# A change to a kernel

A Trainium2 kernel in raw Bass. Each change is traced through the code before it is run; then its result is given, and at the end why.

## The inputs

From the reference program:

~~~python
kernel_name = 'mk_decoder_postln_d1_seqx_r4_8301c0'
~~~

The reference program's inputs, by name, type and shape:

~~~text
x: float32 [2, 1024, 256]
ctx_1024: float32 [2, 77, 256]
mask_SxS2_bf1: bool [1024, 77]
L0_attn_w_qkv: float32 [256, 768]
L0_attn_w_proj: float32 [256, 256]
L0_xattn_Wq: float32 [256, 256]
L0_xattn_bq: float32 [256]
L0_xattn_Wk: float32 [256, 256]
L0_xattn_bk: float32 [256]
L0_xattn_Wv: float32 [256, 256]
L0_xattn_bv: float32 [256]
L0_xattn_Wo: float32 [256, 256]
L0_xattn_bo: float32 [256]
L0_ffn_w1_w: float32 [1024, 256]
L0_ffn_w1_s: float32 [1024]
L0_ffn_w2_w: float32 [1024, 256]
L0_ffn_w2_s: float32 [1024]
L0_ffn_h1_w: float32 [1024, 1024]
L0_ffn_h1_s: float32 [1024]
L0_ffn_h2_w: float32 [1024, 1024]
L0_ffn_h2_s: float32 [1024]
L0_ffn_w3_w: float32 [256, 1024]
L0_ffn_w3_s: float32 [256]
~~~

## The kernel

This version passes the check below. Parts that the changes do not touch are left out, as marked.

~~~python
from contextlib import ExitStack
import numpy as np
import concourse.bass as bass
from concourse import mybir
F32 = mybir.dt.float32
F32R = mybir.dt.float32r
BF16 = mybir.dt.bfloat16
U8 = mybir.dt.uint8
U32 = mybir.dt.uint32
I32 = mybir.dt.int32
ALU = mybir.AluOpType
ACT = mybir.ActivationFunctionType
AXX = mybir.AxisListType.X
P = 128
BATCH, T, D, H, HID, CTX = 2, 1024, 256, 16, 1024, 77
DH = D // H
NT = T // P
KD = D // P
KH = HID // P
NP = H // 2
NG = H // 4
SLOT = 64
MROW = 3 * DH
VW = DH + 1
VROW = H * VW + 16
CP = CTX + 1
CHUNK = 512
NC = T // CHUNK
SCALE = DH ** -0.5
EPS = 1e-5
NEG = -3.0e38
V_LAG = 5
QKBUF = 5
FW = [KD * HID, KD * HID, KH * HID, KH * HID, KH * D]
FO = [sum(FW[:i]) for i in range(6)]
PIECES = 16
PW = FO[5] // PIECES
LOWBITS = 0xFFF
UNITS = [(hh, qt, half) for qt in range(NT) for half in range(1 + qt // 4) for hh in (1, 0)]
NU = len(UNITS)
STEPS = [(g, c, kb) for g in range(NG) for c in range(NC) for kb in range(4 * c + 4)]
LAST = len(STEPS)
NS = LAST // NG
CHUNKS = [(g, c) for g, c, kb in STEPS if kb == 0]
CHUNK_END = [1 + max(s for s in range(LAST) if STEPS[s][:2] == gc) for gc in CHUNKS]
def on_diagonal(s):
    return STEPS[s][2] >= 4 * STEPS[s][1]
def pair_base(p):
    return NS * (p // 2) - (7 if p % 2 == 0 else 1)
def stage_step(p):
    return pair_base(p) - 13
def turn_step(p, i):
    return pair_base(p) - 12 + i
def max_step(p, u):
    return pair_base(p) - 8 + u // 4
def rows_step(p):
    return pair_base(p) - 2
def y_step(n):
    return CHUNK_END[n] + 1
FIRST_STEP = stage_step(0)
FINAL_STEP = y_step(2 * NG - 1)
SHARED = 6
def check_steps(n):
    first = max_step(NP - 1, NU - 1) + 1
    return first + n * (LAST - first) // PIECES
def norm_step(t):
    return (y_step(2 * NG - 2) if t < NT // 2 else FINAL_STEP - NT // 2) + 1 + t
ROUNDS = []
for _s in range(FIRST_STEP, FINAL_STEP + 1):
# ... lines 70 to 72 left out
    if _s == 0:
        EARLY = len(ROUNDS)
ROUND_AT = {r: n for n, r in enumerate(ROUNDS)}
XSTAGE, XTURN, XMAX, XROWS = 9, 8, 7, 6
XLAST = NC * NG
XROUNDS = []
for _s in range(-XSTAGE, XLAST + 2):
# ... lines 80 to 82 left out
    if _s == 0:
        XEARLY = len(XROUNDS)
XROUND_AT = {r: n for n, r in enumerate(XROUNDS)}
XUNITS = [(0, 3), (3, 3), (6, 2)]
XSHARED = 3 * XMAX
XNORM = NG + 2
FFN_STEP = XNORM + NT // 2 + 3
FFN_BANKS = 6
def norm_bank(k, what, t):
    if k == 0:
        if t < NT // 2:
            return {"yt": 0, "proj": 1, "xt": 0, "q": 1}[what]
        return {"yt": 0, "proj": 2, "xt": 4, "q": 6}[what] + t % 2
    return {"yt": 0, "proj": 1, "xt": 0}[what] + (6 if t >= NT // 2 else 0)
def norm_stages(k, s):
    first = [XNORM + t if k else norm_step(t) for t in range(NT)]
    lags = {"yt": 0, "proj": 1, "xt": 3} | ({} if k else {"q": 4})
    return [(what, t) for what, lag in lags.items() for t in range(NT) if first[t] + lag == s]
def bank_before(k, what, t):
    uses = [u for s in range(norm_step(NT - 1) + 5) for u in norm_stages(k, s)]
    uses = [u for u in uses[:uses.index((what, t))] if norm_bank(k, *u) == norm_bank(k, what, t)]
    return uses[-1] if uses else None
def decoder_layer(nc, a):
    with ExitStack() as ctx:
        def sb(name, shape, dt):
            return ctx.enter_context(nc.sbuf_tensor(name, shape, dt))
        ffn_w = sb("ffn_w", [P, FO[5]], F32)
        w_qkv = sb("w_qkv", [P, KD, 3 * D], F32)
        w_proj = sb("w_proj", [P, KD, D], F32)
        w_q = sb("w_q", [P, KD, D], F32)
        w_o = sb("w_o", [P, KD, D], F32)
        bias_q = sb("bias_q", [P, D], F32)
        bias_k = sb("bias_k", [P, D], F32)
        bias_v = sb("bias_v", [P, D], F32)
        bias_o = sb("bias_o", [P, D], F32)
        scale_w3 = sb("scale_w3", [P, D], F32)
        scales = sb("scales", [P, 4, KH], F32)
        cos_t = sb("cos_t", [P, NT, DH], F32)
        sin_t = sb("sin_t", [P, NT, DH], F32)
        ident = sb("ident", [P, P], F32)
        ident_bf = sb("ident_bf", [P, P], BF16)
        causal_bf = sb("causal_bf", [P, P], BF16)
        ones = sb("ones", [P, 1], F32)
        minus_half = sb("minus_half", [P, 1], F32)
        xmask_bias = sb("xmask_bias", [P, NT, CP], BF16)
        xmask_t = sb("xmask_t", [P, T], BF16)
        kx_t = sb("kx_t", [P, NP, 2 * CP], F32R)
        vx = sb("vx", [P, VROW], F32)
        tok = sb("tok", [P, NT, D], F32)
        low_bits = sb("low_bits", [P, PW], U32)
        low_max = sb("low_max", [P, 1], F32)
        low_any = sb("low_any", [1, 1], I32)
        max_raw = sb("max_raw", [P, 2, 2, 2, NT], F32)
        max_split = sb("max_split", [P, 2, 2, 2, NT], F32R)
        max_rows = sb("max_rows", [32, 2, P], F32R)
        recip = sb("recip", [P, 16], F32)
        stats = sb("stats", [P, 2, 6], F32)
        mean_var = sb("mean_var", [P, 2, 2], F32)
        var_eps = sb("var_eps", [P, 2, 1], F32)
        rstd = sb("rstd", [P, 2, 1], F32)
        arena = (nc.sbuf_base + 31) // 32 * 32
        def at(name, shape, dt, offset):
            return nc.alloc_sbuf_tensor_at(name, shape, dt, offset=arena + offset)
        O_V, O_QK, O_STAGE, O_T = 0, 9216, 25600, 33792
        O_P = O_T + QKBUF * 8192
        O_Y = O_P + 16384
        v_sb = at("v_sb", [P, NT, VROW], F32, O_V)
        qk_tok = at("qk_tok", [P, 2, NP, NT, 2 * DH], F32, O_QK)
        x_tok = at("x_tok", [P, NT, D], F32, O_T + 3 * 8192)
        stage = [at(f"stage_{n}", [P, NT * 2, 4, DH], F32R, O_STAGE + 4096 * i)
                 for i, n in enumerate("qk")]
        turned = [[at(f"{n}_t{b}", [P, T], F32R, O_T + 8192 * b + 4096 * i) for i, n in enumerate("qk")]
                  for b in range(QKBUF)]
        x_t = at("x_t", [P, KD, T], F32, O_T + 8192 * (QKBUF - 1))
# ... lines 157 to 160 left out
        w_kv = at("w_kv", [P, 2, KD, D], F32, O_P + 8192)
        ctx_t = at("ctx_t", [P, KD, CTX], F32, O_P + 12288)
        kx_tok = at("kx_tok", [P, NP, 2, DH], F32, O_P + 13312)
        y_t = [at(f"y_t{i}", [P, KD, P], F32, O_T + 4 * 8192 + 1024 * i) for i in range(2)]
# ... lines 165 to 168 left out
        xmask_t_u8 = at("xmask_t_u8", [CTX, T], U8, O_T + 4096)
        x_hl = [at(f"x_{n}", [P, KD, T], F32R, 8192 * i) for i, n in enumerate(("hi", "lo"))]
        hid = [[at(f"hid{b}_{n}", [P, KH, CHUNK], F32R, 25600 + 32768 * b + 16384 * i)
                for i, n in enumerate(("hi", "lo"))] for b in range(2)]
        act_raw = [at(f"act_raw{i}", [P, CHUNK], F32, 16384 + 2048 * i) for i in range(3)]
        silu_sb = at("silu_sb", [P, CHUNK], F32, 22528)
        resid_f = [at(f"resid_f{i}", [P, D], F32, O_Y + 1024 * i) for i in range(2)]
        bank = [ctx.enter_context(nc.psum_tensor(f"bank{i}", [P, CHUNK], F32)) for i in range(8)]
        def sem(name):
            return ctx.enter_context(nc.semaphore(name))
        w_in, mask_in, ffn_scratch_in, ffn_in = sem("w_in"), sem("mask_in"), sem("ffn_scratch_in"), sem("ffn_in")
        qkv_in, ctx_in, rope_in = sem("qkv_in"), sem("ctx_in"), sem("rope_in")
        set_pool, set_dve = sem("set_pool"), sem("set_dve")
        out_done = sem("out_done")
        names = """next_in x_in filled qk_mm v_mm rope_mul rope_add v_evac
# ... lines 184 to 186 left out
            check_op flag_mm flag_set
            yt_mm yt_evac proj_mm ln_add ln_stats ln_aggr ln_eps ln_rstd ln_done xt_mm xt_evac
            q_mm q_add bo_add x_lo
            xstage_hi xstage_lo xround_mm xturn_evac xrows_evac xrows_in0 xrows_in1 xy_norm
            xmax_mm xmax_red xmax_op xscore_mm xexp_done xmask_dve xmask_pool xav_done xy_evac
            ffn_mm ffn_act ffn_gate act_hi act_lo ffn_out""".split()
        S = {n: sem(n) for n in names}
        first, last = S[names[0]].num, S[names[-1]].num
        assert last - first == len(names) - 1
        def load_tokens(sp, b, arrived):
            sp.dma_start(x_t[:], a["x_t"][bass.ds(b, 1)].rearrange("o (k p) t -> p (o k) t", p=P)).then_inc(arrived, 16)
        def load_context(sp, b, arrived):
            sp.dma_start(ctx_t[:], a["ctx_t"][bass.ds(b, 1)].rearrange("o (k p) t -> p (o k) t", p=P)).then_inc(arrived, 16)
            for i, n in enumerate(("w_k", "w_v")):
                sp.dma_start(w_kv[:, i], a[n].rearrange("(k p) n -> p k n", p=P)).then_inc(arrived, 16)
        with nc.Block() as block:
            @block.sync
            def _(sp):
                sp.dma_start(xmask_u8[:], a["mask"].rearrange("(t p) k -> p t k", p=P)).then_inc(mask_in, 16)
                sp.dma_start(xmask_t_u8[:], a["mask_t"]).then_inc(mask_in, 16)
                load_tokens(sp, 0, qkv_in)
                sp.dma_start(w_qkv[:], a["w_qkv"].rearrange("(k p) n -> p k n", p=P)).then_inc(qkv_in, 16)
                sp.dma_start(cos_t[:], a["cos"]).then_inc(rope_in, 16)
                sp.dma_start(sin_t[:], a["sin"]).then_inc(rope_in, 16)
                load_context(sp, 0, ctx_in)
            @block.gpsimd
            def _(pool):
                pool.memset(ident[:], 0.0).then_inc(set_pool, 1)
                pool.memset(ident_bf[:], 0.0).then_inc(set_pool, 1)
                pool.memset(causal_bf[:], 0.0).then_inc(set_pool, 1)
                pool.memset(ones[:], 1.0).then_inc(set_pool, 1)
                pool.memset(minus_half[:], -0.5).then_inc(set_pool, 1)
                pool.memset(kx_t[:].bitcast(F32), 0.0).then_inc(set_pool, 1)
                pool.memset(vx[:], 1.0).then_inc(set_pool, 1)
                pool.wait_ge(set_pool, 7)
                for m in (ident, ident_bf):
                    pool.affine_select(out=m[:], in_=m[:], compare_op=ALU.not_equal, fill=1.0, base=0,
                                       pattern=[[-1, P]], channel_multiplier=1).then_inc(set_pool, 1)
                pool.affine_select(out=causal_bf[:], in_=causal_bf[:], compare_op=ALU.is_ge, fill=NEG, base=0,
                                   pattern=[[-1, P]], channel_multiplier=1).then_inc(set_pool, 1)
            @block.vector
            def _(dve):
                dve.memset(xmask_bias[:], 0.0).then_inc(set_dve, 1)
                dve.wait_ge(mask_in, 32)
                dve.wait_ge(set_dve, 1)
                dve.tensor_scalar(xmask_bias[:, :, 0:CTX], xmask_u8[:], 1.0, -NEG, ALU.subtract,
                                  ALU.mult).then_inc(set_dve, 1)
                dve.tensor_copy(xmask_t[0:CTX], xmask_t_u8[:]).then_inc(set_dve, 1)
        shared = dict(
            a=a, act_raw=act_raw, bank=bank, bias_k=bias_k, bias_o=bias_o, bias_q=bias_q, bias_v=bias_v,
            causal_bf=causal_bf, cos_t=cos_t, ctx_in=ctx_in, ctx_t=ctx_t, ffn_in=ffn_in,
            ffn_scratch_in=ffn_scratch_in, ffn_w=ffn_w, hid=hid, ident=ident, ident_bf=ident_bf, kx_t=kx_t,
            kx_tok=kx_tok, load_context=load_context, load_tokens=load_tokens, low_any=low_any,
            low_bits=low_bits, low_max=low_max, max_raw=max_raw, max_rows=max_rows, max_split=max_split,
            mean_var=mean_var, minus_half=minus_half, ones=ones, out_done=out_done, prob=prob, qk_tok=qk_tok,
            qkv_in=qkv_in, qx_t=qx_t, recip=recip, resid=resid, resid_f=resid_f, rope_a=rope_a, rope_b=rope_b,
            rope_in=rope_in, rstd=rstd, scale_w3=scale_w3, scales=scales, set_dve=set_dve, set_pool=set_pool,
            silu_sb=silu_sb, sin_t=sin_t, stage=stage, stats=stats, tok=tok, turned=turned, v_sb=v_sb,
            var_eps=var_eps, vx=vx, w_in=w_in, w_kv=w_kv, w_o=w_o, w_proj=w_proj, w_q=w_q, w_qkv=w_qkv,
            x1_t=x1_t, x_hl=x_hl, x_t=x_t, x_tok=x_tok, xmask_bias=xmask_bias, xmask_t=xmask_t, y_sb=y_sb,
            y_t=y_t)
        with nc.Fori(0, BATCH) as b:
            with nc.Block() as block:
                build_sequence(nc, block, b, shared, S)
            nc.all_engine_barrier(sems_to_clear=range(first, last + 1))
        nc.sync.wait_ge(out_done, 16 * NT * BATCH)
def build_sequence(nc, block, b, L, S):
    a = L["a"]
    bank, ident, tok, turned, stage, prob = (L[k] for k in ("bank", "ident", "tok", "turned", "stage", "prob"))
    x_t, qk_tok, x_tok, v_sb, y_sb, kx_t, vx = (L[k] for k in ("x_t", "qk_tok", "x_tok", "v_sb", "y_sb", "kx_t", "vx"))
    w_kv, ctx_t, kx_tok = L["w_kv"], L["ctx_t"], L["kx_tok"]
    max_raw, max_split, max_rows, recip = L["max_raw"], L["max_split"], L["max_rows"], L["recip"]
    y_t, x1_t, resid, resid_f, qx_t = L["y_t"], L["x1_t"], L["resid"], L["resid_f"], L["qx_t"]
    x_hl, hid, act_raw, silu_sb, ffn_w, scales = (L[k] for k in ("x_hl", "hid", "act_raw", "silu_sb", "ffn_w", "scales"))
    stats, mean_var, var_eps, rstd = L["stats"], L["mean_var"], L["var_eps"], L["rstd"]
    low_bits, low_max, low_any = L["low_bits"], L["low_max"], L["low_any"]
    qkv_in, rope_in, ctx_in, out_done, w_in, ffn_in, ffn_scratch_in, set_pool, set_dve = (L[k] for k in ("qkv_in", "rope_in", "ctx_in", "out_done", "w_in", "ffn_in", "ffn_scratch_in", "set_pool", "set_dve"))
    A_BANK, S_BANK, Y_BANK, R_BANK = bank[0:2], bank[2:6], bank[6], bank[7]
    def round_bank(n, early):
        return Y_BANK if n < early and n % 2 else R_BANK
    def qkt(p, which):
        return turned[p % QKBUF][which]
    def unit_bank(n):
        return bank[n % SHARED] if n < 2 * NU else A_BANK[n % 2]
    def x_unit_bank(n):
        return bank[n % SHARED] if n < XSHARED else A_BANK[n % 2]
    def v_window(v, h):
        return v[:, VW * h:VW * h + 32]
    def consumer(rounds, n, prefix):
        kind = rounds[n][0]
        count = sum(r[0] == kind for r in rounds[:n + 1])
        name = {"turn": "turn_evac", "rows": "rows_evac", "y": "y_norm"}[kind]
        return S[prefix + name], count * (2 if kind == "y" else 1)
    def w_view(i, dtype):
        n = D if i == 4 else HID
        v = ffn_w[:, FO[i]:FO[i + 1]]
        return (v if dtype is F32 else v.bitcast(dtype)).rearrange("p (k n) -> p k n", n=n)
    @block.sync
    def _(sp):
        with sp.If(b == 0):
            for dst, name in ((L["bias_k"], "bk"), (L["bias_v"], "bv"), (L["bias_q"], "bq"), (L["bias_o"], "bo"), (L["scale_w3"], "s3")):
                sp.dma_start(dst[:], a[name].rearrange("(o n) -> o n", o=1).to_broadcast([P, D])).then_inc(w_in, 16)
            for name in ("w_proj", "w_q", "w_o"):
                sp.dma_start(L[name][:], a[name].rearrange("(k p) n -> p k n", p=P)).then_inc(w_in, 16)
            sp.dma_start(scales[:], a["scales"]).then_inc(w_in, 16)
            for name in ("w1", "w2", "h1", "h2", "w3"):
                sp.dma_start(a["scratch_" + name], a[name]).then_inc(ffn_scratch_in, 16)
        for i in range(1, BATCH):
            with sp.If(b == i):
                sp.wait_ge(out_done, 16 * NT * i)
        for p in range(NP):
            if p == 2:
                with sp.If(b == 0):
                    sp.wait_ge(ffn_scratch_in, 16 * 5)
                    for i, name in enumerate(("w1", "w2", "h1", "h2", "w3")):
                        sp.dma_start(w_view(i, F32), a["scratch_" + name].rearrange("(k p) n -> p k n", p=P)).then_inc(ffn_in, 16)
            if p == 6:
                sp.wait_ge(S["score_mm"], 4 * NS * 2)
                sp.dma_start(x_tok[:], a["x"][bass.ds(b, 1)].rearrange("o (t p) n -> p (o t) n", p=P)).then_inc(S["x_in"], 16)
            sp.wait_ge(S["rows_evac"], p + 1)
            sp.wait_ge(S["turn_evac"], 4 * p + 4)
            sp.wait_ge(S["max_mm"], NU * (p + 1))
            for hh in range(2):
                for r in range(2):
                    q0 = 16 * hh + 8 * r
                    row = SLOT * hh + MROW + r
                    sp.dma_start(qkt(p, 0)[row:row + 1, :].bitcast(F32), max_rows[q0:q0 + 8, p % 2, :].bitcast(F32)).then_inc(S[f"rows_in{p % 2}"], 16)
        for p in range(NP):
            sp.wait_ge(S["xrows_evac"], p + 1)
            sp.wait_ge(S["xturn_evac"], 2 * p + 2)
            sp.wait_ge(S["xmax_mm"], 3 * (p + 1))
            for hh in range(2):
                for r in range(2):
                    q0 = 16 * hh + 8 * r
                    row = SLOT * hh + MROW + r
                    sp.dma_start(qx_t[p][row:row + 1, :].bitcast(F32), max_rows[q0:q0 + 8, p % 2, :].bitcast(F32)).then_inc(S[f"xrows_in{p % 2}"], 16)
        with sp.If(b < BATCH - 1):
            sp.wait_ge(S["ffn_mm"], 36 * NC - 4)
            following = nc.s_assert_within(b + 1, 1, BATCH - 1, skip_runtime_bounds_check_because="the branch is taken below the last sequence alone")
            L["load_tokens"](sp, following, S["next_in"])
            L["load_context"](sp, following, S["next_in"])
            sp.wait_ge(S["next_in"], 16 * 4)
        for t in range(NT):
            sp.wait_ge(S["ln_done"], 2 * NT + t + 1)
            sp.dma_start(a["out"][bass.ds(b, 1)].rearrange("o (t p) n -> p (o t) n", p=P)[:, t, :], tok[:, t, :]
                         ).then_inc(out_done, 16)
    @block.tensor
    def _(pe):
        mm = pe.matmul
        def project_qk(t):
            if t >= 2:
                pe.wait_ge(S["rope_mul"], 3 * (t - 1))
            for k in range(KD):
                i = mm(bank[2 + t % 2][:], x_t[:, k, P * t:P * (t + 1)], L["w_qkv"][:, k, 0:2 * D], start=k == 0, stop=k == KD - 1)
            i.then_inc(S["qk_mm"], 1)
        def project_v(t):
            if t >= 2:
                pe.wait_ge(S["v_evac"], t - 1)
            for k in range(KD):
                i = mm(bank[4 + t % 2][:, 0:D], x_t[:, k, P * t:P * (t + 1)], L["w_qkv"][:, k, 2 * D:3 * D], start=k == 0, stop=k == KD - 1)
            i.then_inc(S["v_mm"], 1)
        def project_ctx():
            for i in range(2):
                for k in range(KD):
                    m = mm(bank[i][0:CTX, 0:D], ctx_t[:, k], w_kv[:, i, k], start=k == 0, stop=k == KD - 1)
                m.then_inc(S["ctx_mm"], 1)
        def turn_ctx(j):
            if j == 0:
                pe.wait_ge(S["ctx_stage"], 3)
            for q in range(4):
                m = pe.transpose(bank[j][:, P * q:P * q + CTX], ctx_pair(4 * j + q), ident[0:CTX, 0:CTX])
            m.then_inc(S["ctx_turn"], 1)
        def ctx_pair(p):
            return stage[1][0:CTX, 2 * p:2 * p + 2].rearrange("p h a e -> p (h a e)").bitcast(F32)
        def use_round(rounds, at, key, prefix):
            n, early = at[key], XEARLY if prefix else EARLY
            if n >= 1 and n >= early:
                pe.wait_ge(*consumer(rounds, n - 1, prefix))
            if 2 <= n <= early:
                pe.wait_ge(*consumer(rounds, n - 2, prefix))
            return round_bank(n, early)
        def values_bank_free(rounds, early, prefix):
            pe.wait_ge(*consumer(rounds, early - 1, prefix))
            pe.wait_ge(*consumer(rounds, early - 2, prefix))
        def turn(p, i):
            if i == 0:
                pe.wait_ge(S["stage_hi"], 2 * (p + 1))
                pe.wait_ge(S["stage_lo"], 2 * (p + 1))
            out = use_round(ROUNDS, ROUND_AT, ("turn", p, i), "")
            st = stage[i // 2][:].bitcast(F32)
            for q in range(4):
                t = 4 * (i % 2) + q
                m = pe.transpose(out[:, P * q:P * (q + 1)], st[:, 2 * t:2 * t + 2].rearrange("p h a e -> p (h a e)"), ident[:])
            m.then_inc(S["round_mm"], 1)
        def max_unit(p, u):
            n = NU * p + u
            if u == 0:
                pe.wait_ge(S["turn_evac"], 4 * (p + 1))
            ahead = SHARED if p < 2 else 2
            if n >= ahead:
                pe.wait_ge(S["max_red"], n - ahead + 1)
            hh, qt, half = UNITS[u]
            k0, k1 = CHUNK * half, min(CHUNK * (half + 1), P * (qt + 1))
            out, r = unit_bank(n), slice(SLOT * hh, SLOT * (hh + 1))
            diagonal = k1 == P * (qt + 1)
            m = mm(out[:, 0:k1 - k0], qkt(p, 0)[r, P * qt:P * (qt + 1)], qkt(p, 1)[r, k0:k1], start=True, stop=not diagonal)
            if diagonal:
                m = mm(out[:, k1 - k0 - P:k1 - k0], L["ident_bf"][:], L["causal_bf"][:], start=False, stop=True)
            m.then_inc(S["max_mm"], 1)
        def rows(p):
            pe.wait_ge(S["max_op"], 3 * (p + 1))
            out = use_round(ROUNDS, ROUND_AT, ("rows", p, 0), "")
            src = max_split[:, p % 2].rearrange("p h r t -> p (h r t)").bitcast(F32)
            pe.transpose(out[0:32, 0:P], src, ident[:]).then_inc(S["round_mm"], 1)
        def y_turn(n):
            pe.wait_ge(S["y_evac"], n + 1)
            use_round(ROUNDS, ROUND_AT, ("y", n, 0), "")
            for i in range(4):
                m = pe.transpose(R_BANK[:, P * i:P * (i + 1)], y_sb[:, P * i:P * (i + 1)], ident[:])
            m.then_inc(S["round_mm"], 1)
        def score(s, j):
            g, c, kb = STEPS[s]
            if s % NS == 0 and j == 0:
                pe.wait_ge(S["rows_in0"], 64 * (g + 1))
                pe.wait_ge(S["rows_in1"], 64 * (g + 1))
            q0 = max(0, kb - 4 * c) * P
            if s:
                pe.wait_ge(S["exp_done"], 4 * (s - 1) + j + 1)
            elif j == 0:
                pe.wait_ge(S["max_red"], 2 * NU)
            p, r = 2 * g + j // 2, slice(SLOT * (j % 2), SLOT * (j % 2 + 1))
            mm(S_BANK[j][:, 0:CHUNK - q0], qkt(p, 1)[r, P * kb:P * (kb + 1)],
               qkt(p, 0)[r, CHUNK * c + q0:CHUNK * (c + 1)], start=True, stop=True).then_inc(S["score_mm"], 1)
        def values(s):
            g, c, kb = STEPS[s]
            pe.wait_ge(S["exp_done"], 4 * s + 4)
            diag = max(0, kb - 4 * c) if kb >= 4 * c else 0
# ... lines 424 to 431 left out
            for j in range(4):
                m = mm(Y_BANK[32 * j:32 * (j + 1), q0:CHUNK], v_window(v_sb[:, kb], 4 * g + j),
                       prob[4 * (s % 2) + j][:, 0:CHUNK - q0], start=kb == 0, stop=kb == 4 * c + 3)
            m.then_inc(S["av_done"], 1)
        def norm_out(k, what, t):
            before = bank_before(k, what, t)
            if before:
                n = NT * k + before[1] + 1
                pe.wait_ge(S[{"yt": "yt_evac", "proj": "ln_add", "xt": "xt_evac", "q": "q_add"}[before[0]]], n)
                if k and before[0] == "xt":
                    pe.wait_ge(S["x_lo"], before[1] + 1)
            return bank[norm_bank(k, what, t)]
# ... lines 444 to 454 left out
        def project_out(k, t):
            pe.wait_ge(S["yt_evac"], NT * k + t + 1)
            out = norm_out(k, "proj", t)
            for i in range(KD):
                m = mm(out[:, 0:D], y_t[t % 2][:, i], L["w_o" if k else "w_proj"][:, i], start=i == 0, stop=i == KD - 1)
            m.then_inc(S["proj_mm"], 1)
        def x_to_features(k, t):
            pe.wait_ge(S["ln_done"], NT * k + t + 1)
            out = norm_out(k, "xt", t)
            for i in range(KD):
                m = pe.transpose(out[:, P * i:P * (i + 1)], tok[:, t, P * i:P * (i + 1)], ident[:])
            m.then_inc(S["xt_mm"], 1)
        def project_q(t):
            pe.wait_ge(S["xt_evac"], t + 1)
            out = norm_out(0, "q", t)
            if t == NT // 2:
                pe.wait_ge(S["y_evac"], 2 * NG)
            for i in range(KD):
                m = mm(out[:, 0:D], x1_t[t % 2][:, i], L["w_q"][:, i], start=i == 0, stop=i == KD - 1)
            m.then_inc(S["q_mm"], 1)
        def norm_products(k, s, which):
            for what, t in norm_stages(k, s):
                if what == "yt" and what in which:
                    y_to_features(k, t)
                if what == "proj" and what in which:
                    project_out(k, t)
                if what == "xt" and what in which:
                    x_to_features(k, t)
                if what == "q" and what in which:
                    project_q(t)
        def x_turn(p, i):
            if i == 0:
                pe.wait_ge(S["xstage_lo"], p + 1)
                pe.wait_ge(S["xstage_hi"], p + 1)
            out = use_round(XROUNDS, XROUND_AT, ("turn", p, i), "x")
            st = stage[0][:].bitcast(F32)
            for q in range(4):
                t = 4 * i + q
                m = pe.transpose(out[:, P * q:P * (q + 1)], st[:, 2 * t:2 * t + 2].rearrange("p h a e -> p (h a e)"), ident[:])
            m.then_inc(S["xround_mm"], 1)
        def x_max(p, u):
# ... lines 496 to 503 left out
            mask = L["xmask_bias"][:, t0:t0 + nt].unsqueeze(2).to_broadcast([P, nt, 2, CP])
            mm(out.rearrange("p (t h k) -> p t h k", h=2, k=CP), L["ident_bf"][:], mask, start=True, stop=False)
            for i in range(nt):
                t = t0 + i
                m = mm(out[:, 2 * CP * i:2 * CP * (i + 1)], qx_t[p][:, P * t:P * (t + 1)], kx_t[:, p], start=False, stop=i == nt - 1)
            m.then_inc(S["xmax_mm"], 1)
        def x_rows(p):
            pe.wait_ge(S["xmax_op"], 2 * (p + 1))
            out = use_round(XROUNDS, XROUND_AT, ("rows", p, 0), "x")
            src = max_split[:, p % 2].rearrange("p h r t -> p (h r t)").bitcast(F32)
            pe.transpose(out[0:32, 0:P], src, ident[:]).then_inc(S["xround_mm"], 1)
        def x_scores(s):
# ... lines 516 to 521 left out
            for j in range(4):
                if s:
                    pe.wait_ge(S["xexp_done"], 4 * (s - 1) + j + 1)
                p, hh = 2 * g + j // 2, j % 2
                r = slice(SLOT * hh, SLOT * (hh + 1))
                mm(S_BANK[j][0:CTX, :], kx_t[r, p, CP * hh:CP * hh + CTX],
                   qx_t[p][r, CHUNK * c:CHUNK * (c + 1)], start=True, stop=True).then_inc(S["xscore_mm"], 1)
        def x_values(s):
            g = s % NG
# ... lines 531 to 536 left out
            for j in range(4):
                m = mm(Y_BANK[32 * j:32 * (j + 1), :], v_window(vx[0:CTX], 4 * g + j),
                       prob[4 * (s % 2) + j][0:CTX, :], start=True, stop=True)
            m.then_inc(S["xav_done"], 1)
        def x_y_turn(n):
            pe.wait_ge(S["xy_evac"], n + 1)
            use_round(XROUNDS, XROUND_AT, ("y", n, 0), "x")
            for i in range(4):
                m = pe.transpose(R_BANK[:, P * i:P * (i + 1)], y_sb[:, P * i:P * (i + 1)], ident[:])
            m.then_inc(S["xround_mm"], 1)
# ... lines 547 to 559 left out
        def ffn(exact):
            dt = F32R if exact else F32
            def view(ap):
                return ap if exact else ap.bitcast(F32)
            for c in range(NC):
                tokens = slice(CHUNK * c, CHUNK * (c + 1))
                pe.wait_ge(S["xt_evac"], NT + 4 * (c + 1))
                pe.wait_ge(S["x_lo"], 4 * (c + 1))
                for m in range(KH):
                    for i in range(2):
# ... lines 570 to 572 left out
                        for k in range(KD):
                            for part in range(2):
                                o = mm(out[:], w_view(i, dt)[:, k, P * m:P * (m + 1)], view(x_hl[part][:, k, tokens]),
                                       start=k + part == 0, stop=(k, part) == (KD - 1, 1))
                        o.then_inc(S["ffn_mm"], 1)
                    if c == 0:
                        norm_products(1, FFN_STEP + m, ("yt", "proj", "xt"))
                for layer in range(2):
                    src = hid[layer]
                    for m in range(KH):
                        n = 16 + 8 * layer + m
                        group_free(c, n)
                        out = bank[(36 * c + n) % FFN_BANKS]
                        for k in range(KH):
                            if m == 0:
                                pe.wait_ge(S["act_hi"], 24 * c + 8 * layer + k + 1)
                                pe.wait_ge(S["act_lo"], 24 * c + 8 * layer + k + 1)
                            for part in range(2):
                                o = mm(out[:], w_view(2 + layer, dt)[:, k, P * m:P * (m + 1)], view(src[part][:, k]),
                                       start=k + part == 0, stop=(k, part) == (KH - 1, 1))
                        o.then_inc(S["ffn_mm"], 1)
                for i in range(4):
                    n = 32 + i
                    group_free(c, n)
                    out = bank[(36 * c + n) % FFN_BANKS]
                    for k in range(KH):
                        if i == 0:
                            pe.wait_ge(S["act_hi"], 24 * c + 16 + k + 1)
                            pe.wait_ge(S["act_lo"], 24 * c + 16 + k + 1)
                        for part in range(2):
                            o = mm(out[:, 0:D], view(hid[0][part][:, k, P * i:P * (i + 1)]), w_view(4, dt)[:, k],
                                   start=k + part == 0, stop=(k, part) == (KH - 1, 1))
                    o.then_inc(S["ffn_mm"], 1)
        pe.wait_ge(set_pool, 10)
        pe.wait_ge(set_dve, 3)
        pe.wait_ge(qkv_in, 16 * 2)
        for t in range(NT + V_LAG):
            if t < NT:
                project_qk(t)
            if t >= V_LAG:
                project_v(t - V_LAG)
            if t == 1:
                pe.wait_ge(ctx_in, 16 * 3)
                project_ctx()
            if t == 5:
                turn_ctx(0)
            if t == 6:
                turn_ctx(1)
        pe.wait_ge(S["v_evac"], NT)
        pe.wait_ge(S["rope_mul"], 3 * NT)
        pe.wait_ge(S["ctx_evac"], 4)
        pe.wait_ge(w_in, 16 * 9)
        for s in range(FIRST_STEP, norm_step(NT - 1) + 5):
            units = [(p, u) for p in range(NP) for u in range(NU) if max_step(p, u) == s]
            for j in range(4):
                if 0 <= s < LAST:
                    score(s, j)
                for unit in units[j:j + 1]:
                    max_unit(*unit)
                for kind, i, k in ROUNDS:
                    if kind == "turn" and j == 1 and turn_step(i, k) == s:
                        turn(i, k)
                    if kind == "rows" and j == 1 and rows_step(i) == s:
# ... lines 636 to 642 left out
        with pe.If(b == 0):
            pe.wait_ge(S["check_op"], PIECES + 3)
            pe.wait_ge(S["q_add"], NT)
            mm(S_BANK[3][0:1, 0:1], low_max[:], L["ones"][:], start=True, stop=True).then_inc(S["flag_mm"], 1)
        pe.wait_ge(S["q_add"], NT)
        for s in range(-XSTAGE, FFN_STEP):
# ... lines 649 to 666 left out
            norm_products(1, s, ("yt", "proj", "xt"))
        pe.wait_ge(ffn_in, 16 * 5)
        with pe.register("low_bits_any") as found:
            pe.reg_load(found, low_any[0:1, 0:1])
            with pe.If_eq(found, 0):
                ffn(exact=True)
            with pe.If_ne(found, 0):
                ffn(exact=False)
    @block.scalar
    def _(act):
        def evac_round(rounds, at, key, prefix, out, name, rows=P, columns=CHUNK):
            act.wait_ge(S[prefix + "round_mm"], at[key] + 1)
            src = round_bank(at[key], XEARLY if prefix else EARLY)[0:rows, 0:columns]
            act.activation(out, src, ACT.Copy).then_inc(S[prefix + name], 1)
        def v_evac(t):
            act.wait_ge(S["v_mm"], t + 1)
            if t == 0:
                act.wait_ge(S["filled"], 3)
            act.activation(v_sb[:, t, 0:H * VW].rearrange("p (h w) -> p h w", w=VW)[:, :, 0:DH],
                           bank[4 + t % 2][:, 0:D].rearrange("p (h e) -> p h e", e=DH), ACT.Copy).then_inc(S["v_evac"], 1)
        def ctx_evac(j):
            act.wait_ge(S["ctx_turn"], j + 1)
            for hh in range(2):
                r = slice(SLOT * hh, SLOT * (hh + 1))
                act.activation(kx_t[r, 4 * j:4 * j + 4, CP * hh:CP * hh + CTX],
                               bank[j][r].rearrange("p (q k) -> p q k", k=P)[:, :, 0:CTX], ACT.Copy).then_inc(S["ctx_evac"], 1)
        def turn_evac(p, i):
            if p >= QKBUF:
                act.wait_ge(S["score_mm"], 4 * NS * ((p - QKBUF) // 2 + 1))
            c = CHUNK * (i % 2)
            evac_round(ROUNDS, ROUND_AT, ("turn", p, i), "", qkt(p, i // 2)[:, c:c + CHUNK], "turn_evac")
        def rows_evac(p):
            if p >= 2:
                act.wait_ge(S[f"rows_in{p % 2}"], 64 * (p // 2))
            evac_round(ROUNDS, ROUND_AT, ("rows", p, 0), "", max_rows[:, p % 2], "rows_evac", 32, P)
        def exps(s, heads):
            g, c, kb = STEPS[s]
            n = CHUNK - max(0, kb - 4 * c) * P
            if s >= 2 and heads[0] == 0:
                act.wait_ge(S["av_done"], s - 1)
            for j in heads:
                act.wait_ge(S["score_mm"], 4 * s + j + 1)
                act.activation(prob[4 * (s % 2) + j][:, 0:n], S_BANK[j][:, 0:n], ACT.Exp, scale=SCALE).then_inc(S["exp_done"], 1)
        def yt_evac(k, t):
            n = NT * k + t
            act.wait_ge(S["yt_mm"], n + 1)
            if n >= 2:
                act.wait_ge(S["proj_mm"], n - 1)
            else:
                act.wait_ge(S["score_mm"], 4 * NS * (NG - 1))
            act.activation(y_t[t % 2][:], bank[norm_bank(k, "yt", t)][:, 0:D].rearrange("p (k n) -> p k n", k=KD), ACT.Copy).then_inc(S["yt_evac"], 1)
        def xt_evac(k, t):
            act.wait_ge(S["xt_mm"], NT * k + t + 1)
            if k == 0 and t >= 2:
                act.wait_ge(S["q_mm"], t - 1)
            out = x_hl[0][:, :, P * t:P * (t + 1)] if k else x1_t[t % 2][:]
            act.activation(out, bank[norm_bank(k, "xt", t)][:, 0:D].rearrange("p (k n) -> p k n", k=KD), ACT.Copy).then_inc(S["xt_evac"], 1)
        def norm_evacs(k, s):
            for what, t in norm_stages(k, s):
                if what == "yt":
                    yt_evac(k, t)
                if what == "xt":
                    xt_evac(k, t)
        def x_exps(s):
            if s >= 2:
                act.wait_ge(S["xav_done"], s - 1)
            for j in range(4):
                act.wait_ge(S["xscore_mm"], 4 * s + j + 1)
                act.activation(prob[4 * (s % 2) + j][0:CTX], S_BANK[j][0:CTX, :], ACT.Exp, scale=SCALE).then_inc(S["xexp_done"], 1)
        act.wait_ge(set_pool, 10)
        for t in range(NT):
            v_evac(t)
            if t == 5:
                ctx_evac(0)
            if t == 6:
                ctx_evac(1)
        act.wait_ge(S["rope_add"], NT)
        for s in range(FIRST_STEP, norm_step(NT - 1) + 5):
            if 0 <= s < LAST:
                exps(s, (0, 1))
            for kind, i, j in ROUNDS:
                if kind == "turn" and turn_step(i, j) == s:
                    turn_evac(i, j)
                if kind == "rows" and rows_step(i) == s:
                    rows_evac(i)
            if 0 <= s < LAST:
                exps(s, (2, 3))
            norm_evacs(0, s)
        act.wait_ge(S["q_mm"], NT)
        act.wait_ge(S["ln_done"], NT)
        for s in range(-XSTAGE, FFN_STEP):
            if 0 <= s + XTURN < NP:
                evac_round(XROUNDS, XROUND_AT, ("turn", s + XTURN, 0), "x", qx_t[s + XTURN][:, 0:CHUNK], "turn_evac")
            if 0 <= s < XLAST:
                x_exps(s)
            if 0 <= s + XTURN < NP:
                evac_round(XROUNDS, XROUND_AT, ("turn", s + XTURN, 1), "x", qx_t[s + XTURN][:, CHUNK:T], "turn_evac")
            if 0 <= s + XROWS < NP:
                p = s + XROWS
# ... lines 766 to 791 left out
    def _(dve):
        tt = dve.tensor_tensor
        def rope(t):
            dve.wait_ge(S["qk_mm"], t + 1)
            if t >= 2:
                dve.wait_ge(S["rope_add"], t - 1)
            x = bank[2 + t % 2][:].rearrange("p (h e) -> p h e", e=DH)
            ra, rb = (r[t % 2][:].rearrange("p (h e) -> p h e", e=DH) for r in (L["rope_a"], L["rope_b"]))
            cos, sin = (L[n][:, t].unsqueeze(1).to_broadcast([P, 2 * H, DH]) for n in ("cos_t", "sin_t"))
            h = DH // 2
            tt(ra, x, cos, ALU.mult).then_inc(S["rope_mul"], 1)
            tt(rb[:, :, 0:h], x[:, :, h:DH], sin[:, :, 0:h], ALU.mult).then_inc(S["rope_mul"], 1)
            tt(rb[:, :, h:DH], x[:, :, 0:h], sin[:, :, h:DH], ALU.mult).then_inc(S["rope_mul"], 1)
        def ctx_add():
# ... lines 806 to 814 left out
            st = stage[1][0:CTX]
            for i, part in enumerate((0, 2)):
                dve.tensor_copy(st[:, :, part], k).then_inc(S["ctx_stage"], 1)
            dve.wait_ge(S["ctx_stage"], 2)
# ... lines 819 to 834 left out
        def reduce_unit(p, u):
            n = NU * p + u
            hh, qt, half = UNITS[u]
            if u == 0 and p >= 2:
                dve.wait_ge(S["max_op"], 3 * (p - 1))
            dve.wait_ge(S["max_mm"], n + 1)
            k = min(CHUNK, P * (qt + 1) - CHUNK * half)
            dve.tensor_reduce(max_raw[:, p % 2, hh, half, qt:qt + 1], unit_bank(n)[:, 0:k], AXX, ALU.max).then_inc(S["max_red"], 1)
# ... lines 843 to 853 left out
        def y_evac(n, x=""):
            if n:
                at, rounds = (XROUND_AT, "xround_mm") if x else (ROUND_AT, "round_mm")
                dve.wait_ge(S[rounds], at[("y", n - 1, 0)] + 1)
            dve.wait_ge(S[x + "av_done"], n + 1 if x else CHUNK_END[n])
            dve.tensor_copy(y_sb[:], Y_BANK[:]).then_inc(S[x + "y_evac"], 1)
# ... lines 860 to 871 left out
        def check_piece(n):
            with dve.If(b == 0):
                if n == 0:
                    dve.wait_ge(ffn_in, 16 * 5)
                dve.wait_ge(S["check_op"], n + 1)
                tt(low_bits[:], low_bits[:], ffn_w[:, PW * n:PW * (n + 1)].bitcast(U32), ALU.bitwise_or).then_inc(S["check_op"], 1)
        def ln_stats(n, xr):
            dve.wait_ge(S["ln_add"], n + 1)
            dve.bn_stats(stats[:, n % 2], xr).then_inc(S["ln_stats"], 1)
            dve.wait_ge(S["ln_stats"], n + 1)
            dve.bn_aggr(mean_var[:, n % 2], stats[:, n % 2]).then_inc(S["ln_aggr"], 1)
        def ln_finish(n, xr):
            dve.wait_ge(S["ln_rstd"], n + 1)
            dve.wait_ge(S["ln_aggr"], n + 1)
            dve.tensor_scalar(tok[:, n % NT], xr, mean_var[:, n % 2, 0:1], rstd[:, n % 2], ALU.subtract, ALU.mult).then_inc(S["ln_done"], 1)
        def residual(k, t):
            n = NT * k + t
            dve.wait_ge(S["proj_mm"], n + 1)
            if n >= 2:
                dve.wait_ge(S["ln_done"], n - 1)
            dve.wait_ge(S["bo_add"] if k else S["x_in"], t + 1 if k else 16)
            tt(resid[t % 2][:], bank[norm_bank(k, "proj", t)][:, 0:D], x_tok[:, t], ALU.add).then_inc(S["ln_add"], 1)
            ln_stats(n, resid[t % 2][:])
        def q_add(t):
            dve.wait_ge(S["q_mm"], t + 1)
            tt(qk_tok[:, 0, :, t], bank[norm_bank(0, "q", t)][:, 0:D].rearrange("p (a e) -> p a e", a=NP),
               L["bias_q"][:].rearrange("p (a e) -> p a e", a=NP), ALU.add).then_inc(S["q_add"], 1)
# ... lines 899 to 919 left out
        def x_split_max(p):
            raw, sp = max_raw[:, p % 2], max_split[:, p % 2]
            dve.wait_ge(S["xmax_red"], 3 * (p + 1))
            if p >= 2:
                dve.wait_ge(S["xround_mm"], XROUND_AT[("rows", p - 2, 0)] + 1)
            dve.tensor_scalar(sp[:, :, 0], raw[:, :, 0], -1.0, None, ALU.mult).then_inc(S["xmax_op"], 1)
            dve.wait_ge(S["xmax_op"], 2 * p + 1)
            dve.scalar_tensor_tensor(out=sp[:, :, 1], in0=raw[:, :, 0], scalar=-1.0, in1=sp[:, :, 0].bitcast(F32),
                                     op0=ALU.mult, op1=ALU.subtract).then_inc(S["xmax_op"], 1)
        def x_mask(s):
            for j in range(2):
                dve.wait_ge(S["xexp_done"], 4 * s + j + 1)
                pr = prob[4 * (s % 2) + j][0:CTX]
                tt(pr, pr, L["xmask_t"][0:CTX, CHUNK * (s // NG):CHUNK * (s // NG + 1)], ALU.mult).then_inc(S["xmask_dve"], 1)
        def input_lo(t):
            dve.wait_ge(S["xt_evac"], NT + t + 1)
            sl = slice(P * t, P * (t + 1))
            tt(x_hl[1][:, :, sl], bank[norm_bank(1, "xt", t)][:, 0:D].rearrange("p (k n) -> p k n", k=KD),
               x_hl[0][:, :, sl].bitcast(F32), ALU.subtract).then_inc(S["x_lo"], 1)
        def norm_work(k, s):
            for what, t in norm_stages(k, s):
                if what == "proj":
                    residual(k, t)
            for what, t in norm_stages(k, s - 1):
                if what == "proj":
                    ln_finish(NT * k + t, resid[t % 2][:])
            for what, t in norm_stages(k, s):
                if what == "q":
                    q_add(t)
                if what == "xt" and k:
                    input_lo(t)
        def hi_part(r, dst):
            dve.tensor_copy(dst, act_raw[r % 3][:]).then_inc(S["act_hi"], 1)
        dve.wait_ge(rope_in, 16 * 2)
        dve.wait_ge(set_pool, 10)
        for t in range(NT):
            rope(t)
            if t == 2:
                dve.wait_ge(w_in, 16 * 9)
                ctx_add()
        for s in range(FIRST_STEP, norm_step(NT - 1) + 5):
            for p in range(NP):
                if stage_step(p) == s:
                    stage_hi(p)
            for p in range(NP):
                for u in range(NU):
                    if max_step(p, u) == s:
                        reduce_unit(p, u)
                if max_step(p, NU - 1) == s:
                    split_max(p)
            for n in range(PIECES):
                if check_steps(n) == s:
                    check_piece(n)
            for n in range(2 * NG):
                if y_step(n) == s:
                    y_norm(n)
                if CHUNK_END[n] == s:
                    y_evac(n)
            if s == LAST:
                with dve.If(b == 0):
                    dve.wait_ge(S["check_op"], PIECES + 1)
                    dve.tensor_scalar(low_bits[:], low_bits[:], LOWBITS, None, ALU.bitwise_and).then_inc(S["check_op"], 1)
                    dve.wait_ge(S["check_op"], PIECES + 2)
                    dve.tensor_reduce(low_max[:], low_bits[:], AXX, ALU.max).then_inc(S["check_op"], 1)
            norm_work(0, s)
# ... lines 985 to 1035 left out
    @block.gpsimd
    def _(pool):
        pt = pool.tensor_tensor
        pool.memset(v_sb[:], 1.0).then_inc(S["filled"], 1)
        pool.memset(stage[0][:, :, 3].bitcast(F32), 0.0).then_inc(S["filled"], 1)
        pool.memset(stage[1][:, :, 3].bitcast(F32), 1.0).then_inc(S["filled"], 1)
        pool.memset(low_bits[:], 0).then_inc(S["check_op"], 1)
        def rope_add(t):
            pool.wait_ge(S["rope_mul"], 3 * (t + 1))
            out = qk_tok[:, :, :, t].rearrange("p a b e -> p (a b) e")
            ra, rb = (r[t % 2][:].rearrange("p (a e) -> p a e", a=2 * NP) for r in (L["rope_a"], L["rope_b"]))
            pt(out, ra, rb, ALU.add).then_inc(S["rope_add"], 1)
        def stage_lo(p):
            for i in range(2):
                pool.wait_ge(S["stage_hi"], 2 * p + i + 1)
                src = qk_tok[:, i, p].rearrange("p t (h e) -> p (t h) e", h=2)
                pt(stage[i][:, :, 1 if i else 2], src, stage[i][:, :, 0].bitcast(F32), ALU.subtract).then_inc(S["stage_lo"], 1)
        def select(s):
            if not on_diagonal(s):
                return
            for j in range(4):
                pool.wait_ge(S["exp_done"], 4 * s + j + 1)
                pr = prob[4 * (s % 2) + j][:, 0:P]
                pool.affine_select(out=pr, in_=pr, compare_op=ALU.is_ge, fill=0.0, base=0,
                                   pattern=[[1, P]], channel_multiplier=-1).then_inc(S["select_done"], 1)
        def ln_rstd(n):
            pool.wait_ge(S["ln_aggr"], n + 1)
            if n >= 2:
                pool.wait_ge(S["ln_done"], n - 1)
            pool.tensor_scalar(var_eps[:, n % 2], mean_var[:, n % 2, 1:2], EPS, None, ALU.add).then_inc(S["ln_eps"], 1)
            pool.wait_ge(S["ln_eps"], n + 1)
            pt(rstd[:, n % 2], var_eps[:, n % 2], L["minus_half"][:], ALU.pow).then_inc(S["ln_rstd"], 1)
        for t in range(NT):
            rope_add(t)
        pool.wait_ge(w_in, 16 * 9)
        for s in range(FIRST_STEP, norm_step(NT - 1) + 5):
            for p in range(1, NP):
# ... lines 1073 to 1079 left out
            for t in range(NT):
                if norm_step(t) + 2 == s:
                    pool.wait_ge(S["ln_done"], t + 1)
                    pt(x_tok[:, t], tok[:, t], L["bias_o"][:], ALU.add).then_inc(S["bo_add"], 1)
        for s in range(-XSTAGE, FFN_STEP):
            if 1 <= s + XSTAGE < NP:
                p = s + XSTAGE
                pool.wait_ge(S["xstage_hi"], p + 1)
                src = qk_tok[:, 0, p].rearrange("p t (h e) -> p (t h) e", h=2)
                pt(stage[0][:, :, 2], src, stage[0][:, :, 0].bitcast(F32), ALU.subtract).then_inc(S["xstage_lo"], 1)
            if 0 <= s < XLAST:
                for j in range(2, 4):
                    pool.wait_ge(S["xexp_done"], 4 * s + j + 1)
                    pr = prob[4 * (s % 2) + j][0:CTX]
                    pt(pr, pr, L["xmask_t"][0:CTX, CHUNK * (s // NG):CHUNK * (s // NG + 1)], ALU.mult).then_inc(S["xmask_pool"], 1)
            if 0 <= s - XNORM - 1 < NT:
                ln_rstd(NT + s - XNORM - 1)
        for c in range(NC):
            for r in range(24):
                n = 24 * c + r
                dst = hid[0 if r < 8 or r >= 16 else 1]
                pool.wait_ge(S["act_hi"], n + 1)
                pt(dst[1][:, r % 8], act_raw[n % 3][:], dst[0][:, r % 8].bitcast(F32), ALU.subtract).then_inc(S["act_lo"], 1)
                if c == 0 and FFN_STEP + r - XNORM - 1 < NT:
# ... lines 1104 to 1106 left out
def rope_tables():
    half = DH // 2
    theta = (np.float32(1.0) / np.float32(10000.0) ** (np.arange(half, dtype=np.float32) / np.float32(half))).astype(np.float32)
    freqs = (np.arange(T, dtype=np.float32)[:, None] * theta[None, :]).astype(np.float32)
    cos = np.repeat(np.cos(freqs), 2, axis=-1).astype(np.float32)
    sin = np.repeat(np.sin(freqs), 2, axis=-1).astype(np.float32)
    sin[:, :half] *= -1
    return [np.ascontiguousarray(t.reshape(NT, P, DH).transpose(1, 0, 2)) for t in (cos, sin)]
def kernel(**inputs):
# ... lines 1116 to 1120 left out
    arrays = {
        "x": g["x"], "x_t": g["x"].transpose(0, 2, 1), "ctx_t": g["ctx_1024"].transpose(0, 2, 1),
        "mask": mask, "mask_t": mask.T,
        "w_qkv": g["L0_attn_w_qkv"], "w_proj": g["L0_attn_w_proj"],
# ... lines 1125 to 1130 left out
    }
    nc = bacc.Bacc("TRN2", target_bir_lowering=False, num_devices=1, dynamic_dma_scratch_size=1024)
    aps, feeds = {}, {}
    for name, arr in arrays.items():
        arr = np.ascontiguousarray(arr)
        feeds["in_" + name] = arr
        aps[name] = nc.dram_tensor("in_" + name, arr.shape, mybir.dt.from_np(arr.dtype), kind="ExternalInput").ap()
    for name in ("w1", "w2", "h1", "h2", "w3"):
        aps["scratch_" + name] = nc.dram_tensor("scratch_" + name, arrays[name].shape, F32).ap()
    aps["out"] = nc.dram_tensor("out_0", (BATCH, T, D), F32, kind="ExternalOutput").ap()
# ... lines 1141 to 1144 left out
~~~

## The check

Each version is built for the chip and then run in the instruction-level simulator with its race detector on. The run must end, and the outputs must be finite and agree with the reference within bounds. A version can fail by a data race, a semaphore race, a deadlock, NaN or inf, wrong values, a read of memory that it has not written, or a refusal by the build. The simulator fills memory that was never written with NaN and refuses most reads of bytes that still belong to an earlier tile.

## Change 1, to the kernel above

~~~diff
--- before.py
+++ after.py
@@ -33,7 +33,7 @@
 QKBUF = 5
 FW = [KD * HID, KD * HID, KH * HID, KH * HID, KH * D]
 FO = [sum(FW[:i]) for i in range(6)]
-PIECES = 16
+PIECES = 22
 PW = FO[5] // PIECES
 LOWBITS = 0xFFF
 UNITS = [(hh, qt, half) for qt in range(NT) for half in range(1 + qt // 4) for hh in (1, 0)]
@@ -121,7 +121,8 @@
         sin_t = sb("sin_t", [P, NT, DH], F32)
         ident = sb("ident", [P, P], F32)
         ident_bf = sb("ident_bf", [P, P], BF16)
-        causal_bf = sb("causal_bf", [P, P], BF16)
+        ident_half = sb("ident_half", [P, 2, P], BF16)
+        causal_half = sb("causal_half", [P, 2, P], BF16)
         ones = sb("ones", [P, 1], F32)
         minus_half = sb("minus_half", [P, 1], F32)
         xmask_bias = sb("xmask_bias", [P, NT, CP], BF16)
@@ -213,17 +214,22 @@
             def _(pool):
                 pool.memset(ident[:], 0.0).then_inc(set_pool, 1)
                 pool.memset(ident_bf[:], 0.0).then_inc(set_pool, 1)
-                pool.memset(causal_bf[:], 0.0).then_inc(set_pool, 1)
+                pool.memset(ident_half[:], 0.0).then_inc(set_pool, 1)
+                pool.memset(causal_half[:], 0.0).then_inc(set_pool, 1)
                 pool.memset(ones[:], 1.0).then_inc(set_pool, 1)
                 pool.memset(minus_half[:], -0.5).then_inc(set_pool, 1)
                 pool.memset(kx_t[:].bitcast(F32), 0.0).then_inc(set_pool, 1)
                 pool.memset(vx[:], 1.0).then_inc(set_pool, 1)
-                pool.wait_ge(set_pool, 7)
+                pool.wait_ge(set_pool, 8)
                 for m in (ident, ident_bf):
                     pool.affine_select(out=m[:], in_=m[:], compare_op=ALU.not_equal, fill=1.0, base=0,
                                        pattern=[[-1, P]], channel_multiplier=1).then_inc(set_pool, 1)
-                pool.affine_select(out=causal_bf[:], in_=causal_bf[:], compare_op=ALU.is_ge, fill=NEG, base=0,
-                                   pattern=[[-1, P]], channel_multiplier=1).then_inc(set_pool, 1)
+                for i, r in enumerate((slice(0, SLOT), slice(SLOT, P))):
+                    pool.wait_ge(set_pool, 10 + 2 * i)
+                    pool.affine_select(out=ident_half[r], in_=ident_half[r], compare_op=ALU.not_equal, fill=1.0, base=0,
+                                       pattern=[[SLOT, 2], [-1, P]], channel_multiplier=1).then_inc(set_pool, 1)
+                    pool.affine_select(out=causal_half[r], in_=causal_half[r], compare_op=ALU.is_ge, fill=NEG, base=0,
+                                       pattern=[[SLOT, 2], [-1, P]], channel_multiplier=1).then_inc(set_pool, 1)
             @block.vector
             def _(dve):
                 dve.memset(xmask_bias[:], 0.0).then_inc(set_dve, 1)
@@ -234,7 +240,7 @@
                 dve.tensor_copy(xmask_t[0:CTX], xmask_t_u8[:]).then_inc(set_dve, 1)
         shared = dict(
             a=a, act_raw=act_raw, bank=bank, bias_k=bias_k, bias_o=bias_o, bias_q=bias_q, bias_v=bias_v,
-            causal_bf=causal_bf, cos_t=cos_t, ctx_in=ctx_in, ctx_t=ctx_t, ffn_in=ffn_in,
+            causal_half=causal_half, ident_half=ident_half, cos_t=cos_t, ctx_in=ctx_in, ctx_t=ctx_t, ffn_in=ffn_in,
             ffn_scratch_in=ffn_scratch_in, ffn_w=ffn_w, hid=hid, ident=ident, ident_bf=ident_bf, kx_t=kx_t,
             kx_tok=kx_tok, load_context=load_context, load_tokens=load_tokens, low_any=low_any,
             low_bits=low_bits, low_max=low_max, max_raw=max_raw, max_rows=max_rows, max_split=max_split,
@@ -391,7 +397,8 @@
             diagonal = k1 == P * (qt + 1)
             m = mm(out[:, 0:k1 - k0], qkt(p, 0)[r, P * qt:P * (qt + 1)], qkt(p, 1)[r, k0:k1], start=True, stop=not diagonal)
             if diagonal:
-                m = mm(out[:, k1 - k0 - P:k1 - k0], L["ident_bf"][:], L["causal_bf"][:], start=False, stop=True)
+                for i in range(2):
+                    m = mm(out[:, k1 - k0 - P:k1 - k0], L["ident_half"][r, i], L["causal_half"][r, i], start=False, stop=i == 1)
             m.then_inc(S["max_mm"], 1)
         def rows(p):
             pe.wait_ge(S["max_op"], 3 * (p + 1))
@@ -603,7 +610,7 @@
                             o = mm(out[:, 0:D], view(hid[0][part][:, k, P * i:P * (i + 1)]), w_view(4, dt)[:, k],
                                    start=k + part == 0, stop=(k, part) == (KH - 1, 1))
                     o.then_inc(S["ffn_mm"], 1)
-        pe.wait_ge(set_pool, 10)
+        pe.wait_ge(set_pool, 14)
         pe.wait_ge(set_dve, 3)
         pe.wait_ge(qkv_in, 16 * 2)
         for t in range(NT + V_LAG):
@@ -733,7 +740,7 @@
             for j in range(4):
                 act.wait_ge(S["xscore_mm"], 4 * s + j + 1)
                 act.activation(prob[4 * (s % 2) + j][0:CTX], S_BANK[j][0:CTX, :], ACT.Exp, scale=SCALE).then_inc(S["xexp_done"], 1)
-        act.wait_ge(set_pool, 10)
+        act.wait_ge(set_pool, 14)
         for t in range(NT):
             v_evac(t)
             if t == 5:
@@ -951,7 +958,7 @@
         def hi_part(r, dst):
             dve.tensor_copy(dst, act_raw[r % 3][:]).then_inc(S["act_hi"], 1)
         dve.wait_ge(rope_in, 16 * 2)
-        dve.wait_ge(set_pool, 10)
+        dve.wait_ge(set_pool, 14)
         for t in range(NT):
             rope(t)
             if t == 2:
~~~

### Trace

1. The diff, hunk by hunk.
   - `PIECES` goes from 16 to 22, which changes `PW`, the width of `low_bits`, `check_steps` and the `check_op` counts.
   - `causal_bf` [128,128] bf16 leaves. `ident_half` and `causal_half`, both [128,2,128] bf16, arrive.
   - The pool set-up has 8 memsets, a wait of 8, two old selects, then a loop of two trips with waits of 10 and 12 and two selects each. All of it increments `set_pool`.
   - `shared` swaps the names.
   - `max_unit` replaces one 128-row mask product by two 64-row products on rows `r`, into the same columns of `unit_bank(n)`.
   - The waits of PE, ACT and DVE on `set_pool` go from 10 to 14.

2. Pieces. `FW` is 2048, 2048, 8192, 8192, 2048, so `FO[5]` is 22528. 22528 / 22 is 1024 exactly, so `PW` is 1024. Piece 0 reads columns 0:1024, piece 10 reads 10240:11264, and piece 21 reads 21504:22528. No column is missed and none is past the end. `low_bits` is [128,1024], which matches each slice.

3. Do all 22 pieces still run before the final AND? `NU` is 4·2 + 4·4 = 24. `NS` is 4+8 = 12 and `LAST` is 48. `pair_base(7)` is 36−1 = 35, and `max_step(7, 23)` is 27+5 = 32, so `first` is 33. `check_steps(0)` is 33, `check_steps(10)` is 33+150//22 = 39, and `check_steps(21)` is 33+315//22 = 47. All lie below 48, and `for n in range(PIECES)` also issues two pieces that share a step.

4. Counts of `check_op`. The pool's `memset(low_bits[:], 0)` gives 1. Piece n waits for n+1 and raises it to n+2: piece 0 waits 1, piece 10 waits 11, piece 21 waits 22 and leaves 23. The AND waits `PIECES + 1` = 23 and gives 24. The reduce waits 24 and gives 25. PE waits `PIECES + 3` = 25. The chain closes. Each piece waits for the previous one, so the read-modify-write of `low_bits` on DVE is ordered. `check_op` is cleared by `sems_to_clear`, and in sequence 1 both waiters on it, DVE and PE, are under `If(b == 0)`.

5. Space per partition. `low_bits` falls from 5632 to 4096 bytes. The new pair takes 1024 bytes where `causal_bf` took 256. The net is 768 bytes less, and the arena follows `nc.sbuf_base`.

6. Counts of `set_pool`. The memsets are ident, ident_bf, ident_half, causal_half, ones, minus_half, kx_t and vx: 8, as waited. Two selects give 10. Trip 0 waits 10 and gives 12; trip 1 waits 12 and gives 14. Only Pool increments, and each wait names the full total issued so far, so no subset of increments can stand in for another. The consumers wait 14. Could the wait of 14 never be met in sequence 1? `set_pool` is created outside `names`, so the clear does not touch it and it stays 14.

7. Do the new selects see their memset? Both memsets come before `pool.wait_ge(set_pool, 8)`. The Trainium skill's GPSIMD page warns that successive Pool instructions do not order the cores; that wait, on completion, supplies the order. Trip 1 works on partitions 64:128, disjoint from trip 0. The two selects of a trip touch different tensors. The operands are in SBUF, which Pool can reach.

8. Values of the new constants, for `r` = 0:64. The expression is p + 64·i − j. For `ident_half` it is zero at j = p + 64i, so block 0 has ones at columns 0..63 and block 1 at 64..127. For `causal_half`, block i holds 0 where j ≤ p+64i and NEG elsewhere. Product i gives out[m,n] = Σ ident_half[p,i,m]·causal_half[p,i,n], which is the causal row m for m = p+64i and zero for the other rows. The sum of i = 0 and 1 is the full causal block. NEG times 0 is finite, so no NaN enters.

9. For `r` = 64:128, does p count from the slice start or from partition 0? The Trainium skill does not say. Counted from the start, the constants repeat step 8 and the mask is exact. Counted from partition 0, block 0 would mask rows 64..127 and block 1 would have no ones, leaving rows 0..63 of head 1 unmasked.

10. What would that second case do? The product feeds only `reduce_unit`, whose maximum is negated and split into the extra rows of q before the exponent. The probabilities above the diagonal are zeroed separately by `select(s)`, `fill=0.0`. A row maximum taken over a wider range is only a larger shift, which the normalisation should cancel unless everything underflows; the lines of `split_max` and `y_norm` are left out, so this is plausible and not fully closed. Finite values would be expected in either reading.

11. Accumulation. Unit 0 is (1,0,0), with columns 0:128: the score product has `start=True, stop=False`, mask 0 adds, mask 1 adds with stop. Unit 12 is UNITS (1,5,0): qt 4 takes units 8..11. For it k1 = min(512, 768) = 512, not diagonal, so one product with `stop=True`. Unit 23 is (0,7,1): k 512:1024, diagonal, mask into columns 384:512. The score product has already written those columns, so the bits are set and both masks add. The increment sits on the last product, so `max_mm` still rises by 1 per unit.

12. Operand rules. `ident_half[r, i]` is [64,128] and `causal_half[r, i]` is [64,128], both bf16, both starting at partition 0 or 64. The output has 128 rows and 128 fp32 columns within one bank. bf16 products in a group opened by an F32R product occurred already in the removed line.

13. Row tiles. The 128-row mask no longer separates unit n (rows 64:128) from unit n+1 (rows 0:64), so they may overlap in the array. Can they meet in one bank? The Trainium skill's PSUM page reports a collision for different row tiles of one tiling mode in one bank × quadrant. Units 0..47 take n % 6 and later ones n % 2, so neighbours differ. Within a unit all three products share one row tile. A bank is reused only after `max_red` reaches n−5 or n−1; at n = 48 the wait is 47, which covers unit 42, the last on bank 0. Score 0 waits `max_red` 48 before `S_BANK`. Scores and units are in different banks after that.

14. Does anything still read `causal_bf` or a count of 10? No printed line does; `ident_bf` remains in `shared` for `x_max`. The DMA into rows 48/49 of `qkt` still waits `max_mm` of NU·(p+1), raised by a later PE product, and matmuls complete in program order.

15. Weighing. The counts, the piece width, the bank order and the operand shapes all close. The riskiest new access is the select on partitions 64:128 with `base=0`; its order is closed by `pool.wait_ge(set_pool, 10 + 2 * i)` and the consumers' 14, and its values are right for slice-relative rows and probably harmless otherwise. The forecast is a pass.

Verdict before the run: it passes the check (chance of passing: 90 in 100).

### Result

The version passed the check. It also gave the right result on a Trainium2 chip.

## Why change 1 passed

A near version failed with a data race:

~~~text
RaceCondition: Serialization hazard (Pool instruction with Q7 core 4 reading SBUF partitions 64-79 then Pool instruction with Q7 core 0 reading SBUF partitions 64-79): the earlier instruction is Pool instruction #15 and engine Pool is only synchronized with Pool instructions through #12 when the current instruction issues; two Q7 cores both reading, or both writing, the same 16 SBUF partitions at the same time can corrupt data and hang the Pool engine (seen on trn2 hardware). Make the Pool engine wait for the earlier instruction's completion before it issues the current one.
Earlier instruction:
[cut]
~~~

From that version to this one:

~~~diff
--- before.py
+++ after.py
@@ -225,5 +225,6 @@
                     pool.affine_select(out=m[:], in_=m[:], compare_op=ALU.not_equal, fill=1.0, base=0,
                                        pattern=[[-1, P]], channel_multiplier=1).then_inc(set_pool, 1)
-                for r in (slice(0, SLOT), slice(SLOT, P)):
+                for i, r in enumerate((slice(0, SLOT), slice(SLOT, P))):
+                    pool.wait_ge(set_pool, 10 + 2 * i)
                     pool.affine_select(out=ident_half[r], in_=ident_half[r], compare_op=ALU.not_equal, fill=1.0, base=0,
                                        pattern=[[SLOT, 2], [-1, P]], channel_multiplier=1).then_inc(set_pool, 1)
~~~

The easiest break is in the Pool set-up. The selects on `ident` and `ident_bf` start at partition 0 and cover 128 partitions, so Q7 core 4 works on 64-79. In trip 1, `ident_half[r]` and `causal_half[r]` start at `SLOT` = 64, and cores are counted from the start partition, so core 0 now works on 64-79. Program order does not hold core 0 back until core 4 has finished.

The near version lacked `pool.wait_ge(set_pool, 10 + 2 * i)`. Its message names core 4, then core 0, both reading 64-79, with Pool synchronised only through #12. The text of instruction #15 is cut. It is likely a full-width select, since a trip-0 select covers 64 partitions from 0 and gives core 4 no share.

The rule comes from the message: two Q7 cores must not both read, or both write, the same 16 partitions at once. Here trip 0 waits for 10, which is 8 memsets plus 2 selects, so every full-width instruction has completed. Trip 1 waits for 12, which adds the trip-0 selects. Whether the 10 alone would satisfy the checker is not run.

The trace in hindsight. The forecast was right, but its reason is incomplete. Steps 6 and 7 decided it: the counts 8, 10, 12, 14 are correct, and step 15 picks the right line. The gap is in step 7, which orders the memsets and compares trip 0 with trip 1. It never compares the full-width selects with trip 1, where partitions 64-79 pass from core 4 to core 0; that is what the wait closes. Step 10 leaned on left-out `split_max` and `y_norm`. The pass shows the outputs are acceptable, but does not settle step 9's question, because step 10 argued that either row count could be harmless.

To carry over. When a Pool instruction starting at a non-zero partition follows one starting at 0, map each core's 16 partitions from each start, and check for a completion wait wherever two cores share a block, even if the tensors differ.
